# A change to a kernel

A Trainium2 kernel in Tile for eight cores. Each change is traced through the code before it is run; then its result is given, and at the end why.

## The inputs

From the reference program:

~~~python
kernel_name = 'mk_adj_ffn_d1_adj_r2_e09bed'
~~~

The reference program's inputs, by name, type and shape, before any split over the cores:

~~~text
x: bfloat16 [128, 128, 256]
adj: bfloat16 [128, 128]
L0_gnn_Wq: bfloat16 [256, 256]
L0_gnn_bq: bfloat16 [256]
L0_gnn_Wk: bfloat16 [256, 256]
L0_gnn_bk: bfloat16 [256]
L0_gnn_Wv: bfloat16 [256, 256]
L0_gnn_bv: bfloat16 [256]
L0_gnn_Wo: bfloat16 [256, 256]
L0_gnn_bo: bfloat16 [256]
L0_ffn_Wg: bfloat16 [256, 8]
L0_ffn_bg: bfloat16 [8]
L0_ffn_W1: bfloat16 [8, 256, 384]
L0_ffn_b1: bfloat16 [8, 384]
L0_ffn_W2: bfloat16 [8, 384, 256]
L0_ffn_b2: bfloat16 [8, 256]
~~~

## The kernel

This version passes the check below. Parts that the changes do not touch are left out, as marked.

~~~python
import numpy as np
import concourse.bass as bass
from concourse import mybir
from concourse.replica_groups import get_cc_xor_peer_info
BF = mybir.dt.bfloat16
HF = mybir.dt.float16
F32 = mybir.dt.float32
I32 = mybir.dt.int32
U32 = mybir.dt.uint32
ALU = mybir.AluOpType
AF = mybir.ActivationFunctionType
AX = mybir.AxisListType
NB, D, NE, HID = 16, 256, 8, 384
SCALE = float(1.0 / np.sqrt(32.0))
DEN_SCALE = 2.0 ** -14
SEGS = [(0, 10), (10, 16)]
NSEG = len(SEGS)
CAPS = [(b - a) * 128 for a, b in SEGS]
BS = 128
W = D + 4
BIG = 1 << 20
NBLKS = [(2 * 128 * (b - a) - NE) // BS + NE for a, b in SEGS]
NBLK = max(NBLKS)
SEG_OF = [s for s, (a, b) in enumerate(SEGS) for _ in range(a, b)]
CHUNKS = [[(t, t + 2) for t in range(a, b, 2)] for a, b in SEGS]
CHUNK_OF = [(t - t % 2, t - t % 2 + 2) for t in range(NB)]
CLAMPED = "every table entry is clamped on the vector engine to the range given here"
FLAGGED = "the flag is 128 less a sum of 128 zeros and ones"
ROWS = [NE * c + 256 for c in CAPS]
def input_shard_spec():
    return {"x": (("core_a", "core_b", "hbm"), None, None)}
def kernel(tc, ins, outs):
# ... lines 33 to 36 left out
    with contextlib.ExitStack() as st:
        st.enter_context(nc.allow_low_precision(reason="integer-valued indices and counts"))
        cst = st.enter_context(tc.sbuf_pool(name="cst", bufs=1))
        wk = st.enter_context(tc.sbuf_pool(name="wk", bufs=2))
        fk = st.enter_context(tc.sbuf_pool(name="fk", bufs=3))
        ast = st.enter_context(contextlib.ExitStack())
        pa = ast.enter_context(tc.psum_pool(name="pa", bufs=1))
        pn = pa.tile([128, 512], F32, name="pn")
        pxp = pa.tile([128, 2, D], F32, name="pxp")
        ptp = pa.tile([128, 512], HF, name="ptp")
        prr = pn[:, 320:512]
        ast2 = st.enter_context(contextlib.ExitStack())
        pas = ast2.enter_context(tc.psum_pool(name="pas", bufs=1))
        pq = pas.tile([128, 512], F32, name="pq")
        psc = [pas.tile([128, 2, 2, 128], F32, name=f"psc{r}") for r in range(4)]
        x_sb = cst.tile([128, NB, D], BF, name="x_sb")
        wq = cst.tile([128, 2, D], BF, name="wq")
        wkk = cst.tile([128, 2, D], BF, name="wkk")
        wv = cst.tile([128, 2, D], BF, name="wv")
        wo = cst.tile([128, 2, D], BF, name="wo")
        wg = cst.tile([128, 2, NE], BF, name="wg")
        w1 = cst.tile([128, NE * 2 * HID], BF, name="w1")
        w2 = cst.tile([128, NE * 3 * D], BF, name="w2")
        adj = cst.tile([128, 128], BF, name="adj")
        brow = cst.tile([8, 128], BF, name="brow")
        b1r = cst.tile([NE, HID], BF, name="b1r")
        bo_row = cst.tile([1, D], BF, name="bo_row")
        bg_row = cst.tile([128, NE], BF, name="bg_row")
# ... lines 65 to 82 left out
        b2all = cst.tile([128, NE * D], BF, name="b2all")
        zt = cst.tile([128, 2 * W], HF, name="zt")
        nc.vector.memset(zt[:].bitcast(F32), 0.0)
        ztv = zt[:].bitcast(I32).rearrange("p (a w) -> p a w", a=2)
        xn2a = cst.tile([128, NB, W], HF, name="xn2a")
        xn2i = xn2a[:].bitcast(I32)
        xg = [nc.dram_tensor(f"xg{s}", (ROWS[s], W), HF) for s in range(NSEG)]
        yg = [nc.dram_tensor(f"yg{s}", (2 * CAPS[s], D), HF) for s in range(NSEG)]
        def clear(s):
            k = ROWS[s] // 256
            for k0 in range(0, k, 8):
                k1 = min(k, k0 + 8)
                nc.sync.dma_start(out=xg[s][256 * k0:256 * k1, :].rearrange("(k p a) d -> p k (a d)", p=128, a=2),
                                  in_=zt[:].unsqueeze(1).to_broadcast([128, k1 - k0, 2 * W]))
        def late_loads(dep):
            nc.gpsimd.tensor_copy(w1[:, 0:1], dep)
            nc.gpsimd.tensor_copy(w2[:, 0:1], dep)
            nc.gpsimd.tensor_copy(b2all[:, 0:1], dep)
            index_columns()
            clear(0)
            nc.sync.dma_start(out=w1[:].rearrange("p (e c n) -> p e c n", e=NE, c=2), in_=g("ffn_W1").rearrange("e (c p) n -> p e c n", p=128))
            nc.sync.dma_start(out=w2[:].rearrange("p (e c n) -> p e c n", e=NE, c=3), in_=g("ffn_W2").rearrange("e (c p) n -> p e c n", p=128))
            nc.sync.dma_start(out=b2all[:], in_=g("ffn_b2").rearrange("(o e) n -> o (e n)", o=1).to_broadcast([128, NE * D]))
            clear(1)
        idh = cst.tile([128, 128], HF, name="idh")
        idb = cst.tile([128, 128], BF, name="idb")
# ... lines 109 to 112 left out
        mhalf = cst.tile([128, 4], F32, name="mhalf")
        nc.gpsimd.memset(mhalf[:], -0.5)
        row1 = cst.tile([128, 128], HF, name="row1")
        nc.gpsimd.memset(row1[:], 0.0)
        nc.gpsimd.memset(row1[0:1, :], 1.0)
        bo_f = cst.tile([128, D], HF, name="bo_f")
        nc.gpsimd.memset(bo_f[:], 0.0)
        mb = cst.tile([128, 128], BF, name="mb")
        big = 1e9 / SCALE
        nc.vector.tensor_scalar(out=mb[:], in0=adj[:], scalar1=big, scalar2=-big, op0=ALU.mult, op1=ALU.add)
        ones_h = cst.tile([128, 128], HF, name="ones_h")
        nc.gpsimd.memset(ones_h[:], 1.0)
        tri = cst.tile([128, 128], HF, name="tri")
        nc.gpsimd.affine_select(out=tri[:], in_=ones_h[:], pattern=[[1, 128]], compare_op=ALU.is_gt,
                                fill=0.0, base=0, channel_multiplier=-1)
        iota_e = cst.tile([128, NE], F32, name="iota_e")
        iota_i = cst.tile([128, 64], I32, name="iota_i")
        nc.gpsimd.iota(iota_i[:, 0:NE], pattern=[[1, NE]], base=0, channel_multiplier=0)
        nc.vector.tensor_copy(iota_e[:], iota_i[:, 0:NE])
        iota_b = cst.tile([128, NBLK], F32, name="iota_b")
        nc.gpsimd.iota(iota_i[:, 8:8 + NBLK], pattern=[[1, NBLK]], base=0, channel_multiplier=0)
        nc.vector.tensor_copy(iota_b[:], iota_i[:, 8:8 + NBLK])
        iota_p = cst.tile([128, 1], F32, name="iota_p")
# ... lines 136 to 138 left out
        for sg in range(NSEG):
            ebase = cst.tile([128, NE], F32, name=f"ebase{sg}")
            nc.vector.tensor_scalar(out=ebase[:], in0=iota_e[:], scalar1=float(CAPS[sg]), scalar2=None, op0=ALU.mult)
            ebases.append(ebase)
        b256 = cst.tile([128, NBLK], F32, name="b256")
        nc.vector.tensor_scalar(out=b256[:], in0=iota_b[:], scalar1=float(BS), scalar2=None, op0=ALU.mult)
        i256 = cst.tile([128, max(CAPS) // BS], F32, name="i256")
        nc.vector.tensor_scalar(out=i256[:], in0=iota_b[:, 0:max(CAPS) // BS], scalar1=float(BS), scalar2=None, op0=ALU.mult)
        le8 = cst.tile([128, NE, NE], F32, name="le8")
        nc.vector.tensor_tensor(out=le8[:], in0=iota_e[:].unsqueeze(1).to_broadcast([128, NE, NE]),
                                in1=iota_e[:].unsqueeze(2).to_broadcast([128, NE, NE]), op=ALU.is_le)
        bT = cst.tile([128, 8], F32, name="bT")
# ... lines 151 to 153 left out
        bvT = cst.tile([128, 2], BF, name="bvT")
# ... lines 155 to 159 left out
        def index_columns():
            nc.gpsimd.memset(ztv[:, :, 0:1], BIG)
            nc.gpsimd.memset(ztv[:, :, W // 2 - 1:W // 2], BIG)
            for sg, (a, b) in enumerate(SEGS):
                for k, col in ((1, 0), (0, W // 2 - 1)):
                    nc.gpsimd.iota(xn2i[:, a:b, col:col + 1], pattern=[[128, b - a], [0, 1]], base=k * CAPS[sg], channel_multiplier=1)
        x1 = cst.tile([128, NB, D], F32, name="x1")
        oh = cst.tile([128, NB, 2, NE], HF, name="oh")
        posi = cst.tile([128, NB, 2], I32, name="posi")
        gt = cst.tile([128, NB, 2], F32, name="gt")
        mvall = cst.tile([128, NB, 2], F32, name="mvall")
        mxs = cst.tile([128, NB, 8], F32, name="mxs")
        xn = cst.tile([128, NB, D], HF, name="xn")
        v = cst.tile([128, 8, 8, 33], HF, name="v")
        nc.gpsimd.memset(v[:, :, :, 32:33], DEN_SCALE)
        def rstd(mv, n, nm):
            rs = wk.tile([128, n], F32, name="rs" + nm)
            ve = wk.tile([128, n], F32, name="ve" + nm)
            nc.vector.tensor_scalar(out=ve[:], in0=mv[:, :, 1], scalar1=1e-5, scalar2=None, op0=ALU.add)
            nc.gpsimd.tensor_tensor(out=rs[:], in0=ve[:], in1=mhalf[:, 0:n], op=ALU.pow)
            return rs
        mv1, rs1 = {}, {}
        def run(*gs):
            gs = list(gs)
            while gs:
                for x in list(gs):
                    if next(x, 0) == 0:
                        gs.remove(x)
        def seq(*gs):
            for x in gs:
                yield from x
        def ln1_stats(n):
            q, j = n // 4, n % 4
            if j == 0:
                mv1[q] = wk.tile([128, 4, 2], F32, name="mva", bufs=3)
            stt = wk.tile([128, 6], F32, name="stta", bufs=4)
            nc.vector.bn_stats(out=stt[:], in_=x_sb[:, n, :])
            yield 1
            nc.vector.bn_aggr(out=mv1[q][:, j, :], in_=stt[:])
        def ln1_fin(q):
            rs1[q] = rstd(mv1[q], 4, "a")
        def ln1_apply(q):
            for j in range(4):
                nc.vector.tensor_scalar(out=xn[:, 4 * q + j, :], in0=x_sb[:, 4 * q + j, :], scalar1=mv1[q][:, j, 0:1],
                                        scalar2=rs1[q][:, j:j + 1], op0=ALU.subtract, op1=ALU.mult)
                yield 1
        qkv = {}
        def qkv_group(q, bk=None):
            xnT = wk.tile([128, 2, 512], HF, name="xnT")
            qT = wk.tile([128, 2, 512], HF, name="qT")
            kT = wk.tile([128, 2, 512], HF, name="kT")
            qkv[q] = (qT, kT)
            bk = bk or [pq[:]] * 6
            def tr(c):
                for j in range(4):
                    nc.tensor.transpose(ptp[:, 128 * j:128 * j + 128], xn[:, 4 * q + j, 128 * c:128 * c + 128], idh[:])
                nc.vector.tensor_copy(xnT[:, c, :], ptp[:])
            def proj_qk(w, dst, b0, c):
                po = bk[b0 + c]
                for k in range(2):
                    nc.tensor.matmul(po, w[:, k, 128 * c:128 * c + 128], xnT[:, k, :], start=(k == 0), stop=(k == 1))
                nc.scalar.activation(dst[:, c, :], po, AF.Identity, bias=bT[:, b0 + c:b0 + c + 1])
            def proj_v(jj):
                po = bk[4 + jj]
                for j in range(2):
                    for k in range(2):
                        nc.tensor.matmul(po[:, D * j:D * j + D], xnT[:, k, 128 * (2 * jj + j):128 * (2 * jj + j) + 128], wv[:, k, :],
                                         start=(k == 0), stop=(k == 1))
                vs = 4 * (q % 2) + 2 * jj
                nc.scalar.copy(v[:, vs:vs + 2, :, 0:32], po.rearrange("p (j h d) -> p j h d", j=2, h=8))
# ... lines 230 to 232 left out
        def scores(u):
# ... lines 234 to 238 left out
            E_ = wk.tile([128, 4, 2, 2, 128], BF, name="E_")
# ... lines 240 to 251 left out
        def attnv_mm(u, b):
            E_ = Es[u]
            for c in range(2):
                for r in range(4):
                    h = 4 * c + r
                    nc.tensor.matmul(nm[:, h, :], E_[:, r, b, c, :], v[:, (2 * u + b) % 8, h, :], start=True, stop=True)
        def attnv_n(u, b):
            if b == 0:
                ans[u] = wk.tile([128, 2, 8, 32], HF, name="an")
            rec = wk.tile([128, 8], F32, name="rec")
            nc.vector.reciprocal(rec[:], nm[:, :, 32])
            nc.vector.scalar_tensor_tensor(out=ans[u][:, b], in0=nm[:, :, 0:32], scalar=DEN_SCALE,
                                           in1=rec[:].unsqueeze(2).to_broadcast([128, 8, 32]), op0=ALU.mult, op1=ALU.mult)
        mv2s, xn2s, rss, aTs = {}, {}, {}, {}
        tpj = ptp[:].rearrange("p (j c n) -> p j c n", j=2, c=2)
        def proj_t(u):
            an = ans[u]
            for j in range(2):
                for c in range(2):
                    nc.tensor.transpose(tpj[:, j, c, :], an[:, j, 4 * c:4 * c + 4, :].rearrange("p h d -> p (h d)"), idh[:])
        def proj_e(u):
            aT = wk.tile([128, 2, 2, 128], HF, name="aT")
            nc.vector.tensor_copy(aT[:], tpj)
            aTs[u] = aT
        def proj_x(u):
            nc.tensor.matmul(pxp[:], idb[:], x_sb[:, 2 * u:2 * u + 2, :], start=True, stop=False, skip_group_check=True)
            nc.tensor.matmul(pxp[:], row1[:], bo_f[:].unsqueeze(1).to_broadcast([128, 2, D]), start=False, stop=False, skip_group_check=True)
        def proj_o(u):
            aT = aTs.pop(u)
            for j in range(2):
                for c in range(2):
                    nc.tensor.matmul(pxp[:, j, :], aT[:, j, c, :], wo[:, c, :], start=False, stop=(j == 1 and c == 1), skip_group_check=True)
            nc.scalar.copy(x1[:, 2 * u:2 * u + 2, :], pxp[:])
        def ln2_stats(u):
            mv = mvall[:, 2 * u:2 * u + 2, :]
            mv2s[u] = mv
            stt = wk.tile([128, 2, 6], F32, name="sttb")
            for j in range(2):
                nc.vector.bn_stats(out=stt[:, j, :], in_=x1[:, 2 * u + j, :])
                yield 1
            for j in range(2):
                nc.vector.bn_aggr(out=mv[:, j, :], in_=stt[:, j, :])
                yield 1
            rss[u] = rstd(mv, 2, "b")
        def ln2_apply(u):
            mv, rs = mv2s.pop(u), rss.pop(u)
            xn2 = xn2a[:, 2 * u:2 * u + 2, 2:2 + D]
            for j in range(2):
                nc.vector.tensor_scalar(out=xn2[:, j, :], in0=x1[:, 2 * u + j, :], scalar1=mv[:, j, 0:1],
                                        scalar2=rs[:, j:j + 1], op0=ALU.subtract, op1=ALU.mult)
            xn2s[u] = xn2
        def route_t(u):
            xn2 = xn2s[u]
            tp = ptp[:].rearrange("p (c j n) -> p c j n", c=2, j=2)
            for c in range(2):
                for j in range(2):
                    nc.tensor.transpose(tp[:, c, j, :], xn2[:, j, 128 * c:128 * c + 128], idh[:])
        def route_e(u):
            xn2T = wk.tile([128, 2, 256], HF, name="xn2T")
            nc.vector.tensor_copy(xn2T[:], ptp[:].rearrange("p (c n) -> p c n", c=2))
            xn2s[u, "T"] = xn2T
        def route_r(u):
            xn2T = xn2s.pop((u, "T"))
            rp = pxp[:, 0, 0:16].rearrange("p (j e) -> p j e", j=2)
            for j in range(2):
                for c in range(2):
                    nc.tensor.matmul(rp[:, j, :], xn2T[:, c, 128 * j:128 * j + 128], wg[:, c, :],
                                     start=(c == 0), stop=(c == 1), skip_group_check=True)
        acc_prev = [None]
        As = {}
        def route_top(u):
            t = 2 * u
            rp = pxp[:, 0, 0:16].rearrange("p (j e) -> p j e", j=2)
            s = wk.tile([128, 2, NE], F32, name="s")
            nc.vector.tensor_tensor(out=s[:], in0=rp, in1=bg_row[:].unsqueeze(1).to_broadcast([128, 2, NE]), op=ALU.add)
            yield 1
            ix = wk.tile([128, 2, 8], U32, name="ix")
# ... lines 329 to 334 left out
            ixf = wk.tile([128, 2, 2], F32, name="ixf")
# ... lines 336 to 340 left out
            A = wk.tile([128, 2, NE], HF, name="A")
            nc.vector.tensor_tensor(out=A[:], in0=oh[:, t:t + 2, 0, :], in1=oh[:, t:t + 2, 1, :], op=ALU.add)
            As[u] = A
        def route_rank(u):
            t = 2 * u
            A = As.pop(u)
            rk = prr[:, 0:16].rearrange("p (j e) -> p j e", j=2)
            first = t == SEGS[SEG_OF[t]][0]
            for j in range(2):
                nc.tensor.matmul(rk[:, j, :], tri[:], A[:, j, :], start=True, stop=(first and j == 0), skip_group_check=True)
                if not first:
                    nc.tensor.matmul(rk[:, j, :], ones_h[:], acc_prev[0][:], start=False, stop=(j == 0), skip_group_check=True)
                if j == 1:
                    nc.tensor.matmul(rk[:, j, :], ones_h[:], A[:, 0, :], start=False, stop=True, skip_group_check=True)
            acc = wk.tile([128, NE], HF, name="acc", bufs=3)
            nc.vector.tensor_tensor(out=acc[:], in0=A[:, 0, :], in1=A[:, 1, :], op=ALU.add)
            if not first:
                nc.vector.tensor_tensor(out=acc[:], in0=acc[:], in1=acc_prev[0][:], op=ALU.add)
            acc_prev[0] = acc
        def route_pos(u):
            t = 2 * u
            rk = prr[:, 0:16].rearrange("p (j e) -> p j e", j=2)
            rkb = wk.tile([128, 2, NE], F32, name="rkb")
            nc.vector.tensor_tensor(out=rkb[:], in0=rk, in1=ebases[SEG_OF[t]][:].unsqueeze(1).to_broadcast([128, 2, NE]), op=ALU.add)
            yield 1
            tmp = wk.tile([128, 2, 2, NE], F32, name="tmp")
            nc.vector.tensor_tensor(out=tmp[:], in0=oh[:, t:t + 2], in1=rkb[:].unsqueeze(2).to_broadcast([128, 2, 2, NE]), op=ALU.mult)
            yield 1
            nc.vector.tensor_reduce(out=posi[:, t:t + 2, :], in_=tmp[:], axis=AX.X, op=ALU.add)
        def scatter(u, j):
            t = 2 * u
            seg = SEG_OF[t]
            for k, c0 in ((0, 2), (1, 0)):
                inst = nc.gpsimd.indirect_dma_start(
                    out=xg[seg][:, :], out_offset=bass.IndirectOffsetOnAxis(ap=posi[:, t + j, k:k + 1], axis=0),
                    in_=xn2a[:, t + j, c0:c0 + D + 2], in_offset=None, element_offset=c0)
                tc.declare_no_dep(inst.ins, group=f"sc{seg}", reason="scatters write distinct rows")
                tc.add_to_no_dep_group(f"sc{seg}", inst.ins)
        def gates(seg):
            a, b = SEGS[seg]
            TPS = b - a
            d12 = wk.tile([128, TPS], F32, name=f"d12{seg}", bufs=1)
            nc.vector.tensor_tensor(out=d12[:], in0=mxs[:, a:b, 1], in1=mxs[:, a:b, 0], op=ALU.subtract)
            ge = wk.tile([128, TPS], F32, name=f"ge{seg}", bufs=1)
            nc.scalar.activation(ge[:], d12[:], AF.Exp)
            gp = wk.tile([128, TPS], F32, name=f"gp{seg}", bufs=1)
            nc.vector.tensor_scalar(out=gp[:], in0=ge[:], scalar1=1.0, scalar2=None, op0=ALU.add)
            nc.vector.reciprocal(gt[:, a:b, 0], gp[:])
            nc.vector.tensor_tensor(out=gt[:, a:b, 1], in0=gt[:, a:b, 0], in1=ge[:], op=ALU.mult)
        def table(seg, tabs):
            cp = prr[:, 32:40]
            nc.tensor.matmul(cp, ones_h[:], acc_prev[0][:], start=True, stop=True, skip_group_check=True)
            n256, NBLK, CAP = CAPS[seg] // BS, NBLKS[seg], CAPS[seg]
            gtm = wk.tile([128, NE, n256], F32, name=f"gtm{seg}", bufs=1)
            nc.vector.tensor_tensor(out=gtm[:], in0=cp.unsqueeze(2).to_broadcast([128, NE, n256]),
                                    in1=i256[:, 0:n256].unsqueeze(1).to_broadcast([128, NE, n256]), op=ALU.is_gt)
            nbk = wk.tile([128, NE], F32, name="nbk")
            nc.vector.tensor_reduce(out=nbk[:], in_=gtm[:], axis=AX.X, op=ALU.add)
            lm = wk.tile([128, NE, NE], F32, name="lm")
            nc.vector.tensor_tensor(out=lm[:], in0=le8[:], in1=nbk[:].unsqueeze(1).to_broadcast([128, NE, NE]), op=ALU.mult)
            ends = wk.tile([128, NE], F32, name="ends")
            nc.vector.tensor_reduce(out=ends[:], in_=lm[:], axis=AX.X, op=ALU.add)
            geb = wk.tile([128, NBLK, NE], F32, name=f"geb{seg}", bufs=1)
            nc.vector.tensor_tensor(out=geb[:], in0=iota_b[:, 0:NBLK].unsqueeze(2).to_broadcast([128, NBLK, NE]),
                                    in1=ends[:].unsqueeze(1).to_broadcast([128, NBLK, NE]), op=ALU.is_ge)
            ebk = wk.tile([128, NBLK], F32, name=f"ebk{seg}", bufs=1)
            nc.vector.tensor_reduce(out=ebk[:], in_=geb[:], axis=AX.X, op=ALU.add)
            voff = wk.tile([128, NE], F32, name="voff")
            nc.vector.tensor_scalar(out=voff[:], in0=nbk[:], scalar1=-float(BS), scalar2=float(CAP), op0=ALU.mult, op1=ALU.add)
            nc.vector.tensor_tensor(out=geb[:], in0=geb[:], in1=voff[:].unsqueeze(1).to_broadcast([128, NBLK, NE]), op=ALU.mult)
            off = wk.tile([128, NBLK], F32, name=f"off{seg}", bufs=1)
            nc.vector.tensor_reduce(out=off[:], in_=geb[:], axis=AX.X, op=ALU.add)
            nc.vector.tensor_tensor(out=off[:], in0=off[:], in1=b256[:, 0:NBLK], op=ALU.add)
            tbl = wk.tile([1, 3, NBLK], I32, name=f"tbl{seg}", bufs=1)
            nc.vector.tensor_scalar(out=tbl[:, 0, :], in0=off[0:1, :], scalar1=float(NE * CAP), scalar2=None, op0=ALU.min)
            nc.vector.tensor_scalar(out=tbl[:, 1, :], in0=ebk[0:1, :], scalar1=float(NE - 1), scalar2=768.0, op0=ALU.min, op1=ALU.mult)
            nc.vector.tensor_scalar(out=tbl[:, 2, :], in0=ebk[0:1, :], scalar1=float(NE - 1), scalar2=float(D), op0=ALU.min, op1=ALU.mult)
            ohb = wk.tile([NE, NBLK], BF, name=f"ohb{seg}", bufs=1)
            nc.vector.tensor_scalar(out=ohb[:], in0=ebk[0:NE, :], scalar1=iota_p[0:NE, :], scalar2=None, op0=ALU.is_equal)
            yield 1
            bps = prr[:, 48:48 + 3 * NBLK].rearrange("p (c b) -> p c b", c=3)
            for c in range(3):
                nc.tensor.matmul(bps[:, c, :], b1r[:, 128 * c:128 * c + 128], ohb[:], start=True, stop=True, skip_group_check=True)
            yield 1
            bias = wk.tile([128, 3, NBLK], F32, name=f"bias{seg}", bufs=1)
            nc.vector.tensor_copy(bias[:], bps)
            _, offs = nc.values_load_multi_w_load_instructions(tbl[0:1, 0, :], engines=[mybir.EngineType.SP], min_val=0, max_val=NE * CAP,
                skip_runtime_bounds_check_because=CLAMPED)
            tabs.append((offs, tbl, bias))
            yield 1
            gates(seg)
        def table_regs(offs, tbl, bias, eng=mybir.EngineType.DVE):
            _, wofs = nc.values_load_multi_w_load_instructions(tbl[0:1, 1, :], engines=[mybir.EngineType.PE], min_val=0, max_val=(NE - 1) * 768,
                skip_runtime_bounds_check_because=CLAMPED)
            _, eids = nc.values_load_multi_w_load_instructions(tbl[0:1, 2, :], engines=[eng], min_val=0, max_val=(NE - 1) * D,
                skip_runtime_bounds_check_because=CLAMPED)
            return offs, wofs, eids, bias
        xTs, hTs, dis = {}, {}, {}
        xbs = {}
        def blk_ld(seg, b, offs):
            xb = fk.tile([128, W], HF, name=f"xb{seg}", bufs=8 if seg == 0 else NBLKS[1])
            nc.sync.dma_start(out=xb[:], in_=xg[seg][bass.ds(offs[b], BS), :])
            xbs[seg, b] = xb
        def blk_x(pf, tbufs, seg, b, offs, wofs, eids, bias):
            xb = xbs.pop((seg, b))
            tp = pf.tile([128, 2, 128], HF, name="tpb", bufs=tbufs)
            for c in range(2):
                nc.tensor.transpose(tp[:, c, :], xb[:, 2 + 128 * c:130 + 128 * c], idh[:])
            xT = fk.tile([128, 2, 128], HF, name="xT", bufs=5)
            nc.vector.tensor_copy(xT[:], tp[:])
            xi = xb[:].bitcast(I32)
            di = fk.tile([128, 1], I32, name="di", bufs=6)
            nc.vector.scalar_tensor_tensor(out=di[:], in0=xi[:, 0:1], scalar=float(BIG), in1=xi[:, W // 2 - 1:W // 2],
                                           op0=ALU.subtract, op1=ALU.add)
            xTs[seg, b] = xT
            dis[seg, b] = di
        def dyn(w, base, reg, n):
            return w[:, base:base + (NE - 1) * 768 + n][:, bass.ds(reg, n)]
        def blk_h(pf, hbufs, seg, b, offs, wofs, eids, bias):
            xT = xTs.pop((seg, b))
            ps = pf.tile([128, 3, 128], F32, name="ps1", bufs=hbufs)
            for c in range(3):
                for k in range(2):
                    nc.tensor.matmul(ps[:, c, :], dyn(w1, k * HID + 128 * c, wofs[b], 128), xT[:, k, :],
                                     start=(k == 0), stop=(k == 1))
            hT = fk.tile([128, 3, 128], HF, name="hT", bufs=4)
            for c in range(3):
                nc.scalar.activation(hT[:, c, :], ps[:, c, :], AF.Gelu, bias=bias[:, c, b:b + 1])
            hTs[seg, b] = hT
        def blk_y(pf, ybufs, seg, b, offs, wofs, eids, bias):
            hT = hTs.pop((seg, b))
            yp = pf.tile([128, D], F32, name="yp", bufs=ybufs)
            for c in range(3):
                nc.tensor.matmul(yp[:], hT[:, c, :], dyn(w2, c * D, wofs[b], D), start=(c == 0), stop=(c == 2 and seg == 0))
            yb = fk.tile([128, D], HF, name="yb", bufs=8)
            if seg == 0:
                nc.vector.tensor_tensor(out=yb[:], in0=yp[:], in1=b2all[:, bass.ds(eids[b], D)], op=ALU.add)
            else:
                nc.tensor.matmul(yp[:], row1[:], b2all[:, bass.ds(eids[b], D)], start=False, stop=True)
                nc.scalar.copy(yb[:], yp[:])
            inst = nc.gpsimd.indirect_dma_start(
                out=yg[seg][:, :], out_offset=bass.IndirectOffsetOnAxis(ap=dis.pop((seg, b))[:], axis=0),
                in_=yb[:], in_offset=None, bounds_check=2 * CAPS[seg] - 1, oob_is_err=False)
            tc.declare_no_dep(inst.ins, group=f"yc{seg}", reason="every token's two results are distinct rows")
            tc.add_to_no_dep_group(f"yc{seg}", inst.ins)
        def blocks(pf, bufs, seg, b0, b1, tab, lead=2):
            for i in range(b0, b1 + lead):
                if seg == 0 and i == b0:
                    for b in range(b0, min(b0 + 7, b1)):
                        blk_ld(seg, b, tab[0])
                elif seg == 0 and i + 6 < b1:
                    blk_ld(seg, i + 6, tab[0])
                if i < b1:
                    blk_x(pf, bufs[0], seg, i, *tab)
                if b0 <= i - lead + 1 < b1:
                    blk_h(pf, bufs[1], seg, i - lead + 1, *tab)
                if b0 <= i - lead < b1:
                    blk_y(pf, bufs[2], seg, i - lead, *tab)
                    yield 1
        obs = {}
        ysd = {}
        def fetch(c0, c1):
            seg = SEG_OF[c0]
            a = c0 - SEGS[seg][0]
            rows = yg[seg][:, :].rearrange("(k t p) d -> k p t d", k=2, p=128)
            ysd[c0] = []
            for k in range(2):
                y = fk.tile([128, c1 - c0, D], HF, name=f"y{k}", bufs=4)
                (nc.scalar if seg else nc.sync).dma_start(out=y[:], in_=rows[k][:, a:a + c1 - c0, :])
                ysd[c0].append(y)
        def combine(t):
            c0, c1 = CHUNK_OF[t]
            if t == c0:
                obs[c0] = x_sb[:, c0:c1, :]
            ys = ysd[c0]
            nc.vector.scalar_tensor_tensor(out=x1[:, t, :], in0=ys[0][:, t - c0, :], scalar=gt[:, t, 0:1], in1=x1[:, t, :],
                                           op0=ALU.mult, op1=ALU.add)
            nc.vector.scalar_tensor_tensor(out=obs[c0][:, t - c0, :], in0=ys[1][:, t - c0, :], scalar=gt[:, t, 1:2], in1=x1[:, t, :],
                                           op0=ALU.mult, op1=ALU.add)
            if t == c1 - 1:
                send(c0)
        def send(c0):
            dst, recv = landing[c0], sems[c0]
            for arm in tc.SwitchCoreId([mybir.EngineType.Pool]):
                rank = arm.logical % 8
                if rank:
                    peer = get_cc_xor_peer_info(arm.logical, rank, node_id_4=arm.node_id_4)
                    cc.remote_dma(dst[:, rank - 1], obs[c0], remote_sem=recv, pid=peer.peer_pid, routing_id=peer.peer_routing_id,
                                  dma_engine_mask=peer.peer_dma_mask)
                else:
                    cc.wait_entry_barrier(synchronizes=[dst[:]])
                    inc = 0
# ... lines 533 to 536 left out
        def store(c0, c1):
            for arm in tc.SwitchCoreId([mybir.EngineType.SP]):
                if arm.logical % 8 == 0:
                    for r in range(8):
                        src = landing[c0][:, r - 1] if r else obs[c0]
                        nc.sync.dma_start(out=out[16 * r + c0:16 * r + c1].rearrange("b t d -> t b d"), in_=src)
        def attention_flag():
            ok = wk.tile([128, NB], F32, name="ok", bufs=1)
            nc.vector.tensor_scalar(out=ok[:], in0=mvall[:, :, 1], scalar1=1e30, scalar2=None, op0=ALU.is_lt)
            okm = wk.tile([128, 1], HF, name="okm", bufs=1)
            nc.vector.tensor_reduce(out=okm[:], in_=ok[:], axis=AX.X, op=ALU.min)
            nc.tensor.matmul(prr[:, 160:161], ones_h[:], okm[:], start=True, stop=True, skip_group_check=True)
            fl = wk.tile([1, 1], I32, name="fl", bufs=1)
            nc.vector.tensor_scalar(out=fl[:], in0=prr[0:1, 160:161], scalar1=-1.0, scalar2=128.0, op0=ALU.mult, op1=ALU.add)
            return fl
        def exact_path():
            for sg in range(NSEG):
                clear(sg)
                n = 2 * CAPS[sg] // 256
                ztz = wk.tile([128, 2, 512], HF, name="qT")
                nc.vector.memset(ztz[:].bitcast(F32), 0.0)
                nc.sync.dma_start(out=yg[sg][:, :].rearrange("(k p a) d -> p k (a d)", p=128, a=2),
                                  in_=ztz[:, 0:1, :].to_broadcast([128, n, 512]))
            nc.vector.memset(gt[:], 0.0)
            b1T = wk.tile([128, 3, NE], F32, name="b1T", bufs=1)
            if True:
                bk = [pn, ptp, pxp]
                pt = bk[1][:, 0:256].rearrange("p (c n) -> p c n", c=2)
                ptb = bk[1][:].bitcast(BF)[:, 0:256]
                pp = bk[0][:, 0:256].rearrange("p (c n) -> p c n", c=2)
                pS = bk[0][:, 256:384]
# ... lines 568 to 570 left out
                idf = wk.tile([128, 128], F32, name="idf", bufs=1)
# ... lines 572 to 575 left out
                with tc.For_i(0, NB, 1) as i:
                    at = lambda t: t[:, bass.ds(i, 1), :].rearrange("p o d -> p (o d)")
                    xi = wk.tile([128, 2, 512], HF, name="xnT")
                    nc.vector.tensor_copy(xi[:, 0, 0:D], at(xn))
                    for c in range(2):
                        nc.tensor.transpose(pt[:, c, :], xi[:, 0, 128 * c:128 * c + 128], idh[:])
                    xT = fk.tile([128, 2, 128], HF, name="xT", bufs=5)
                    nc.vector.tensor_copy(xT[:], pt)
                    qk = []
                    for w, nm_, b0 in ((wq, "qT", 0), (wkk, "kT", 2)):
                        tf = wk.tile([128, 2, 512], HF, name=nm_)
                        f = tf[:].rearrange("p c n -> p (c n)").bitcast(F32)[:, 0:256].rearrange("p (c n) -> p c n", c=2)
                        for c in range(2):
                            for k in range(2):
                                nc.tensor.matmul(pp[:, c, :], w[:, k, 128 * c:128 * c + 128], xT[:, k, :], start=(k == 0), stop=(k == 1))
                            nc.scalar.activation(f[:, c, :], pp[:, c, :], AF.Identity, bias=bT[:, b0 + c:b0 + c + 1])
                        qk.append(f)
                    vt = wk.tile([128, 2, 8, 32], HF, name="an")
                    vf = vt[:].rearrange("p a h d -> p (a h d)").bitcast(F32)
                    for k in range(2):
                        nc.tensor.matmul(po, xT[:, k, :], wv[:, k, :], start=(k == 0), stop=(k == 1))
                    nc.vector.tensor_copy(vf, po)
                    sA = wk.tile([128, 4, 2, 2, 128], BF, name="E_")
                    sf = sA[:].rearrange("p a b c n -> p (a b c n)").bitcast(F32)
                    sB = wk.tile([128, 4, 2, 2, 128], BF, name="E_")
                    pf_ = sB[:].rearrange("p a b c n -> p (a b c n)").bitcast(F32)
                    mx = wk.tile([128, 3, 8], F32, name="mxx")
                    for h in range(8):
                        c, r = h // 4, h % 4
                        sh = sf[:, 128 * h:128 * h + 128]
                        nc.tensor.matmul(pS, qk[0][32 * r:32 * r + 32, c, :], qk[1][32 * r:32 * r + 32, c, :], start=True, stop=True)
                        nc.vector.tensor_tensor(out=sh, in0=pS, in1=mb[:], op=ALU.add)
                        nc.vector.tensor_reduce(out=mx[:, 0, h:h + 1], in_=sh, axis=AX.X, op=ALU.max)
                        nc.vector.tensor_scalar(out=sh, in0=sh, scalar1=mx[:, 0, h:h + 1], scalar2=None, op0=ALU.subtract)
                        nc.scalar.activation(sh, sh, AF.Exp, scale=SCALE)
                        nc.vector.tensor_reduce(out=mx[:, 1, h:h + 1], in_=sh, axis=AX.X, op=ALU.add)
                        nc.vector.reciprocal(mx[:, 2, h:h + 1], mx[:, 1, h:h + 1])
                        nc.vector.tensor_scalar(out=sh, in0=sh, scalar1=mx[:, 2, h:h + 1], scalar2=None, op0=ALU.mult)
                        nc.tensor.transpose(pT, sh, idf[:])
                        nc.vector.tensor_copy(pf_[:, 128 * h:128 * h + 128], pT)
                        nc.tensor.matmul(po[:, 32 * h:32 * h + 32], pf_[:, 128 * h:128 * h + 128], vf[:, 32 * h:32 * h + 32],
                                         start=True, stop=True, skip_group_check=True)
                    av = wk.tile([128, 2, 2, 128], BF, name="aT")
                    nc.vector.tensor_copy(av[:, 0].rearrange("p c n -> p (c n)"), po)
                    for c in range(2):
                        nc.tensor.transpose(ptb[:, 128 * c:128 * c + 128], av[:, 0, c, :], idb[:])
                    nc.vector.tensor_copy(av[:, 1].rearrange("p c n -> p (c n)"), ptb[:, 0:256])
                    nc.tensor.matmul(py, row1[:], bo_f[:], start=True, stop=False)
                    for c in range(2):
                        nc.tensor.matmul(py, av[:, 1, c, :], wo[:, c, :], start=False, stop=(c == 1))
                    nc.vector.tensor_tensor(out=at(x1), in0=py, in1=at(x_sb), op=ALU.add)
                    stt = wk.tile([128, 6], F32, name="stx")
                    nc.vector.bn_stats(out=stt[:], in_=at(x1))
                    mv = wk.tile([128, 1, 2], F32, name="mvx")
                    nc.vector.bn_aggr(out=mv[:, 0, :], in_=stt[:])
                    rs = rstd(mv, 1, "x")
                    xn2 = fk.tile([128, D], HF, name="yb", bufs=8)
                    nc.vector.tensor_scalar(out=xn2[:], in0=at(x1), scalar1=mv[:, 0, 0:1], scalar2=rs[:], op0=ALU.subtract, op1=ALU.mult)
                    for c in range(2):
                        nc.tensor.transpose(pt[:, c, :], xn2[:, 128 * c:128 * c + 128], idh[:])
                    x2T = fk.tile([128, 2, 128], HF, name="xT", bufs=5)
                    nc.vector.tensor_copy(x2T[:], pt)
                    for k in range(2):
                        nc.tensor.matmul(po[:, 0:NE], x2T[:, k, :], wg[:, k, :], start=(k == 0), stop=(k == 1))
                    lg = wk.tile([128, NE], F32, name="lgx")
                    nc.vector.tensor_tensor(out=lg[:], in0=po[:, 0:NE], in1=bg_row[:], op=ALU.add)
                    m8 = wk.tile([128, NE], F32, name="m8x")
                    nc.vector.max(out=m8[:], in_=lg[:])
                    ix = wk.tile([128, NE], U32, name="ixx")
                    nc.vector.max_index(out=ix[:], in_max=m8[:], in_values=lg[:])
                    ixf = wk.tile([128, 2], F32, name="ixfx")
                    nc.vector.tensor_copy(ixf[:], ix[:, 0:2])
                    gg = wk.tile([128, 3], F32, name="ggx")
                    nc.vector.tensor_tensor(out=gg[:, 0:1], in0=m8[:, 1:2], in1=m8[:, 0:1], op=ALU.subtract)
                    nc.scalar.activation(gg[:, 1:2], gg[:, 0:1], AF.Exp)
                    nc.vector.tensor_scalar(out=gg[:, 2:3], in0=gg[:, 1:2], scalar1=1.0, scalar2=None, op0=ALU.add)
                    nc.vector.reciprocal(gg[:, 0:1], gg[:, 2:3])
                    nc.vector.tensor_tensor(out=gg[:, 1:2], in0=gg[:, 0:1], in1=gg[:, 1:2], op=ALU.mult)
                    we = wk.tile([128, 2, NE], F32, name="wex")
                    for k in range(2):
                        nc.vector.tensor_scalar(out=we[:, k, :], in0=iota_e[:], scalar1=ixf[:, k:k + 1], scalar2=gg[:, k:k + 1],
                                                op0=ALU.is_equal, op1=ALU.mult)
                    nc.vector.tensor_tensor(out=we[:, 0, :], in0=we[:, 0, :], in1=we[:, 1, :], op=ALU.add)
                    for e in range(NE):
                        hT = fk.tile([128, 3, 128], HF, name="hT", bufs=4)
                        for c in range(3):
                            for k in range(2):
                                o = e * 768 + k * HID + 128 * c
                                nc.tensor.matmul(pS, w1[:, o:o + 128], x2T[:, k, :], start=(k == 0), stop=(k == 1))
                            nc.scalar.activation(hT[:, c, :], pS, AF.Gelu, bias=b1T[:, c, e:e + 1])
                        for c in range(3):
                            o = e * 768 + c * D
                            nc.tensor.matmul(py, hT[:, c, :], w2[:, o:o + D], start=(c == 0), stop=(c == 2))
                        yt = wk.tile([128, 2, 8, 32], HF, name="an")
                        yf = yt[:].rearrange("p a h d -> p (a h d)").bitcast(F32)
                        nc.vector.tensor_tensor(out=yf, in0=py, in1=b2all[:, D * e:D * e + D], op=ALU.add)
                        nc.vector.scalar_tensor_tensor(out=at(x1), in0=yf, scalar=we[:, 0, e:e + 1], in1=at(x1), op0=ALU.mult, op1=ALU.add)
        for i in range(14):
            nc.tensor.matmul(pq[:], zt[:, 0:128], zt[:, 0:512], start=True, stop=True)
        run(*[ln1_stats(n) for n in range(4)])
        ln1_fin(0)
        run(ln1_apply(0))
        ms = st.enter_context(contextlib.ExitStack())
        ms.enter_context(tc.manual_schedule(engines={mybir.EngineType.PE, mybir.EngineType.Activation, mybir.EngineType.DVE, mybir.EngineType.Pool}))
        bank = lambda t: t[:].rearrange("p b c n -> p (b c n)")
        g0 = qkv_group(0, [pq[:], pn[:], pxp[:].rearrange("p a n -> p (a n)"), bank(psc[3]), pq[:], pn[:]])
        for i, f in enumerate(g0[:6]):
            f()
            if i == 2:
                late_loads(qkv[0][0][:, 0, 0:1])
        scores(0)
        for f in g0[6:]:
            f()
        run(*[ln1_stats(n) for n in range(4, 8)])
        ln1_fin(1)
        run(*[ln1_stats(n) for n in range(8, 12)])
        run(ln1_apply(1))
        ln1_fin(2)
        mkqkv = lambda gq: qkv_group(gq, [pq[:], pn[:], pq[:], pq[:], pn[:], pq[:]]) if gq < NB // 4 else [lambda: None] * 8
        pcn = mkqkv(1)
        for f in pcn[:3]:
            f()
        tabs, gens = [], []
        NPRE = 12
        NU = NB // 2
        pc = []
        nop = lambda: None
        def step(lst):
            for ge in list(lst):
                if next(ge, 0) == 0:
                    lst.remove(ge)
        none = lambda: iter(())
        for u in range(NU + 3):
            if u == NU:
                ms.close()
                ast2.close()
            gq = u // 2 + 1
            even = u % 2 == 0
# ... lines 714 to 741 left out
            if live(u - 2):
                route_t(u - 2)
            run(route_pos(u - 3) if live(u - 3) else none(), ln2_stats(u - 1) if live(u - 1) else none())
            if live(u - 2):
                route_e(u - 2)
            if live(u - 3):
                scatter(u - 3, 0)
                scatter(u - 3, 1)
            (pcn[3] if even else pc[6])()
            if live(u - 2):
                route_r(u - 2)
            (pcn[4] if even else pc[7])()
            fill = none()
            if not even and gq + 2 < NB // 4:
                fill = seq(*[ln1_stats(4 * (gq + 2) + i) for i in range(4)])
            elif even and gq + 1 < NB // 4:
                fill = ln1_apply(gq + 1)
            run(route_top(u - 2) if live(u - 2) else none(), fill)
            if not even and gq + 2 < NB // 4:
                ln1_fin(gq + 2)
            (pcn[5] if even else pcn[2])()
            if live(u - 3) and any(2 * (u - 3) + 2 == b for _, b in SEGS):
                gens.append(table(SEG_OF[2 * (u - 3)], tabs))
            step(gens)
        while gens:
            step(gens)
        flag = attention_flag()
        tabs[0] = table_regs(*tabs[0])
        bad = nc.values_load(flag[0:1, 0:1], min_val=0, max_val=128, skip_runtime_bounds_check_because=FLAGGED)
        pf = ast2.enter_context(tc.psum_pool(name="pf", bufs=1, reuse_waits="tile"))
        FB = (1, 2, 2)
        run(blocks(pf, FB, 0, 0, NPRE, tabs[0]))
        with tc.If(bad > 0):
            exact_path()
        ms = st.enter_context(contextlib.ExitStack())
        ms.enter_context(tc.manual_schedule(engines={mybir.EngineType.PE, mybir.EngineType.Activation, mybir.EngineType.DVE, mybir.EngineType.Pool, mybir.EngineType.SP}))
        nxt = 0
        for i, _ in enumerate(blocks(pf, FB, 0, NPRE, NBLKS[0], tabs[0], 3)):
            while i >= 3 and nxt < min(NBLKS[1], 2 * (i - 2)):
                blk_ld(1, nxt, tabs[1][0])
                nxt += 1
        for b in range(nxt, NBLKS[1]):
            blk_ld(1, b, tabs[1][0])
        tabs[1] = table_regs(*tabs[1], eng=mybir.EngineType.PE)
        firsts = [a for ch in CHUNKS for a, _ in ch]
        landing = {a: cst.tile([128, 7, b - a, D], BF, name=f"ev{a}") for ch in CHUNKS for a, b in ch}
        cc = st.enter_context(tc.collective(replica_groups=[list(range(8))], shared_outs=[landing[a][:] for a in firsts], sems=len(firsts)))
        sems = dict(zip(firsts, cc.sems))
        done = []
        def steps(seg):
            chs = CHUNKS[seg]
            for c in chs[:2]:
                fetch(*c)
            yield 1
            for i, c in enumerate(chs):
                if i + 2 < len(chs):
                    fetch(*chs[i + 2])
                for t in range(*c):
                    combine(t)
                    yield 1
                done.append(c)
        prev = steps(0)
        for b, _ in enumerate(blocks(pf, FB, 1, 0, NBLKS[1], tabs[1], 3)):
            if b > 0 and next(prev, 0) == 0 or len(done) > 1:
                if done:
                    store(*done.pop(0))
        run(prev)
        ms.close()
        for _ in steps(1):
            if done:
                store(*done.pop(0))
        while done:
            store(*done.pop(0))
~~~

## The check

Each version is built for the chip and then run in the instruction-level simulator with its race detector on. The run must end, and the outputs must be finite and agree with the reference within bounds. A version can fail by a data race, a semaphore race, a deadlock, NaN or inf, wrong values, a read of memory that it has not written, or a refusal by the build. The simulator fills memory that was never written with NaN and refuses most reads of bytes that still belong to an earlier tile. Tile gives a tile its slot at its first write; tiles of one tag take their slots in the order in which the code first writes them, while other ready work may be reordered; a deadlock over slots is found when the kernel is built.

## Change 1, to the kernel above

~~~diff
--- before.py
+++ after.py
@@ -435,19 +435,20 @@
             _, eids = nc.values_load_multi_w_load_instructions(tbl[0:1, 2, :], engines=[eng], min_val=0, max_val=(NE - 1) * D,
                 skip_runtime_bounds_check_because=CLAMPED)
             return offs, wofs, eids, bias
-        xTs, hTs, dis = {}, {}, {}
+        xTs, hTs, dis, pfs = {}, {}, {}, []
         xbs = {}
         def blk_ld(seg, b, offs):
             xb = fk.tile([128, W], HF, name=f"xb{seg}", bufs=8 if seg == 0 else NBLKS[1])
             nc.sync.dma_start(out=xb[:], in_=xg[seg][bass.ds(offs[b], BS), :])
             xbs[seg, b] = xb
-        def blk_x(pf, tbufs, seg, b, offs, wofs, eids, bias):
+        def blk_x(tp, seg, b, offs, wofs, eids, bias):
             xb = xbs.pop((seg, b))
-            tp = pf.tile([128, 2, 128], HF, name="tpb", bufs=tbufs)
+            if tp is None:
+                tp = pfs[0].tile([128, 2, 128], HF, name="tpb")[:]
             for c in range(2):
                 nc.tensor.transpose(tp[:, c, :], xb[:, 2 + 128 * c:130 + 128 * c], idh[:])
             xT = fk.tile([128, 2, 128], HF, name="xT", bufs=5)
-            nc.vector.tensor_copy(xT[:], tp[:])
+            nc.vector.tensor_copy(xT[:], tp)
             xi = xb[:].bitcast(I32)
             di = fk.tile([128, 1], I32, name="di", bufs=6)
             nc.vector.scalar_tensor_tensor(out=di[:], in0=xi[:, 0:1], scalar=float(BIG), in1=xi[:, W // 2 - 1:W // 2],
@@ -456,9 +457,10 @@
             dis[seg, b] = di
         def dyn(w, base, reg, n):
             return w[:, base:base + (NE - 1) * 768 + n][:, bass.ds(reg, n)]
-        def blk_h(pf, hbufs, seg, b, offs, wofs, eids, bias):
+        def blk_h(ps, seg, b, offs, wofs, eids, bias):
             xT = xTs.pop((seg, b))
-            ps = pf.tile([128, 3, 128], F32, name="ps1", bufs=hbufs)
+            if ps is None:
+                ps = pfs[0].tile([128, 3, 128], F32, name="ps1", bufs=2)[:]
             for c in range(3):
                 for k in range(2):
                     nc.tensor.matmul(ps[:, c, :], dyn(w1, k * HID + 128 * c, wofs[b], 128), xT[:, k, :],
@@ -467,35 +469,38 @@
             for c in range(3):
                 nc.scalar.activation(hT[:, c, :], ps[:, c, :], AF.Gelu, bias=bias[:, c, b:b + 1])
             hTs[seg, b] = hT
-        def blk_y(pf, ybufs, seg, b, offs, wofs, eids, bias):
+        def blk_y(yp, seg, b, offs, wofs, eids, bias):
             hT = hTs.pop((seg, b))
-            yp = pf.tile([128, D], F32, name="yp", bufs=ybufs)
+            if yp is None:
+                yp = pfs[0].tile([128, D], F32, name="yp", bufs=2)[:]
             for c in range(3):
-                nc.tensor.matmul(yp[:], hT[:, c, :], dyn(w2, c * D, wofs[b], D), start=(c == 0), stop=(c == 2 and seg == 0))
+                nc.tensor.matmul(yp, hT[:, c, :], dyn(w2, c * D, wofs[b], D), start=(c == 0), stop=(c == 2 and seg == 0))
             yb = fk.tile([128, D], HF, name="yb", bufs=8)
             if seg == 0:
-                nc.vector.tensor_tensor(out=yb[:], in0=yp[:], in1=b2all[:, bass.ds(eids[b], D)], op=ALU.add)
+                nc.vector.tensor_tensor(out=yb[:], in0=yp, in1=b2all[:, bass.ds(eids[b], D)], op=ALU.add)
             else:
-                nc.tensor.matmul(yp[:], row1[:], b2all[:, bass.ds(eids[b], D)], start=False, stop=True)
-                nc.scalar.copy(yb[:], yp[:])
+                nc.tensor.matmul(yp, row1[:], b2all[:, bass.ds(eids[b], D)], start=False, stop=True)
+                nc.scalar.copy(yb[:], yp)
             inst = nc.gpsimd.indirect_dma_start(
                 out=yg[seg][:, :], out_offset=bass.IndirectOffsetOnAxis(ap=dis.pop((seg, b))[:], axis=0),
                 in_=yb[:], in_offset=None, bounds_check=2 * CAPS[seg] - 1, oob_is_err=False)
             tc.declare_no_dep(inst.ins, group=f"yc{seg}", reason="every token's two results are distinct rows")
             tc.add_to_no_dep_group(f"yc{seg}", inst.ins)
-        def blocks(pf, bufs, seg, b0, b1, tab, lead=2):
-            for i in range(b0, b1 + lead):
-                if seg == 0 and i == b0:
-                    for b in range(b0, min(b0 + 7, b1)):
+        wide = []
+        def blocks(seg, tab, lead=3):
+            n = NBLKS[seg]
+            for i in range(n + lead):
+                if seg == 0:
+                    for b in range(0 if i == 0 else i + 6, min(i + 7, n)):
                         blk_ld(seg, b, tab[0])
-                elif seg == 0 and i + 6 < b1:
-                    blk_ld(seg, i + 6, tab[0])
-                if i < b1:
-                    blk_x(pf, bufs[0], seg, i, *tab)
-                if b0 <= i - lead + 1 < b1:
-                    blk_h(pf, bufs[1], seg, i - lead + 1, *tab)
-                if b0 <= i - lead < b1:
-                    blk_y(pf, bufs[2], seg, i - lead, *tab)
+                if i < n:
+                    blk_x(ptp[:, 0:256].rearrange("p (c n) -> p c n", c=2) if wide and i % 2 else None, seg, i, *tab)
+                if 0 <= i - lead + 1 < n:
+                    b = i - lead + 1
+                    blk_h(pn[:, 0:384].rearrange("p (c n) -> p c n", c=3) if wide and b % 3 == 2 else None, seg, b, *tab)
+                if 0 <= i - lead < n:
+                    b = i - lead
+                    blk_y(pxp[:, 0, :] if wide and b % 3 == 2 else None, seg, b, *tab)
                     yield 1
         obs = {}
         ysd = {}
@@ -558,6 +563,11 @@
                 nc.sync.dma_start(out=yg[sg][:, :].rearrange("(k p a) d -> p k (a d)", p=128, a=2),
                                   in_=ztz[:, 0:1, :].to_broadcast([128, n, 512]))
             nc.vector.memset(gt[:], 0.0)
+            for xb in xbs.values():
+                for col in (0, W // 2 - 1):
+                    nc.vector.memset(xb[:].bitcast(I32)[:, col:col + 1], BIG)
+            for di in dis.values():
+                nc.vector.memset(di[:], BIG)
             b1T = wk.tile([128, 3, NE], F32, name="b1T", bufs=1)
             if True:
                 bk = [pn, ptp, pxp]
@@ -579,8 +589,8 @@
                     nc.vector.tensor_copy(xi[:, 0, 0:D], at(xn))
                     for c in range(2):
                         nc.tensor.transpose(pt[:, c, :], xi[:, 0, 128 * c:128 * c + 128], idh[:])
-                    xT = fk.tile([128, 2, 128], HF, name="xT", bufs=5)
-                    nc.vector.tensor_copy(xT[:], pt)
+                    xT = wk.tile([128, 2, 256], HF, name="xn2T")[:, :, 0:128]
+                    nc.vector.tensor_copy(xT, pt)
                     qk = []
                     for w, nm_, b0 in ((wq, "qT", 0), (wkk, "kT", 2)):
                         tf = wk.tile([128, 2, 512], HF, name=nm_)
@@ -629,12 +639,12 @@
                     mv = wk.tile([128, 1, 2], F32, name="mvx")
                     nc.vector.bn_aggr(out=mv[:, 0, :], in_=stt[:])
                     rs = rstd(mv, 1, "x")
-                    xn2 = fk.tile([128, D], HF, name="yb", bufs=8)
-                    nc.vector.tensor_scalar(out=xn2[:], in0=at(x1), scalar1=mv[:, 0, 0:1], scalar2=rs[:], op0=ALU.subtract, op1=ALU.mult)
+                    xn2 = wk.tile([128, 2, 2, 128], HF, name="aT")[:].rearrange("p a c n -> p (a c n)")[:, 0:D]
+                    nc.vector.tensor_scalar(out=xn2, in0=at(x1), scalar1=mv[:, 0, 0:1], scalar2=rs[:], op0=ALU.subtract, op1=ALU.mult)
                     for c in range(2):
                         nc.tensor.transpose(pt[:, c, :], xn2[:, 128 * c:128 * c + 128], idh[:])
-                    x2T = fk.tile([128, 2, 128], HF, name="xT", bufs=5)
-                    nc.vector.tensor_copy(x2T[:], pt)
+                    x2T = wk.tile([128, 2, 256], HF, name="xn2T")[:, :, 0:128]
+                    nc.vector.tensor_copy(x2T, pt)
                     for k in range(2):
                         nc.tensor.matmul(po[:, 0:NE], x2T[:, k, :], wg[:, k, :], start=(k == 0), stop=(k == 1))
                     lg = wk.tile([128, NE], F32, name="lgx")
@@ -657,7 +667,7 @@
                                                 op0=ALU.is_equal, op1=ALU.mult)
                     nc.vector.tensor_tensor(out=we[:, 0, :], in0=we[:, 0, :], in1=we[:, 1, :], op=ALU.add)
                     for e in range(NE):
-                        hT = fk.tile([128, 3, 128], HF, name="hT", bufs=4)
+                        hT = wk.tile([128, 2, 512], HF, name="xnT")[:].rearrange("p c n -> p (c n)")[:, 0:384].rearrange("p (c n) -> p c n", c=3)
                         for c in range(3):
                             for k in range(2):
                                 o = e * 768 + k * HID + 128 * c
@@ -768,16 +778,17 @@
         flag = attention_flag()
         tabs[0] = table_regs(*tabs[0])
         bad = nc.values_load(flag[0:1, 0:1], min_val=0, max_val=128, skip_runtime_bounds_check_because=FLAGGED)
-        pf = ast2.enter_context(tc.psum_pool(name="pf", bufs=1, reuse_waits="tile"))
-        FB = (1, 2, 2)
-        run(blocks(pf, FB, 0, 0, NPRE, tabs[0]))
-        with tc.If(bad > 0):
-            exact_path()
-        ms = st.enter_context(contextlib.ExitStack())
-        ms.enter_context(tc.manual_schedule(engines={mybir.EngineType.PE, mybir.EngineType.Activation, mybir.EngineType.DVE, mybir.EngineType.Pool, mybir.EngineType.SP}))
+        pf = st.enter_context(tc.psum_pool(name="pf", bufs=1, reuse_waits="tile"))
+        pfs.append(pf)
         nxt = 0
-        for i, _ in enumerate(blocks(pf, FB, 0, NPRE, NBLKS[0], tabs[0], 3)):
-            while i >= 3 and nxt < min(NBLKS[1], 2 * (i - 2)):
+        for i, _ in enumerate(blocks(0, tabs[0])):
+            if i == NPRE:
+                with tc.If(bad > 0):
+                    exact_path()
+                ms = st.enter_context(contextlib.ExitStack())
+                ms.enter_context(tc.manual_schedule(engines={mybir.EngineType.PE, mybir.EngineType.Activation, mybir.EngineType.DVE, mybir.EngineType.Pool, mybir.EngineType.SP}))
+                wide.append(1)
+            while i >= NPRE + 3 and nxt < min(NBLKS[1], 2 * (i - NPRE - 2)):
                 blk_ld(1, nxt, tabs[1][0])
                 nxt += 1
         for b in range(nxt, NBLKS[1]):
@@ -801,7 +812,7 @@
                     yield 1
                 done.append(c)
         prev = steps(0)
-        for b, _ in enumerate(blocks(pf, FB, 1, 0, NBLKS[1], tabs[1], 3)):
+        for b, _ in enumerate(blocks(1, tabs[1])):
             if b > 0 and next(prev, 0) == 0 or len(done) > 1:
                 if done:
                     store(*done.pop(0))
~~~

### Trace

1. Hunks in order.
 - `pfs` list added beside `xTs, hTs, dis`.
 - `blk_x` takes `tp`, either None (tag `tpb` from `pfs[0]`, 1 slot) or a given view.
 - `blk_h` takes `ps` (tag `ps1`, 2 slots, or a view).
 - `blk_y` takes `yp` (tag `yp`, 2 slots, or a view).
 - `blocks` loses `pf, bufs, b0, b1`. It runs all `NBLKS[seg]` with lead 3 and passes views of `ptp`, `pn`, `pxp` when `wide` is set.
 - `exact_path` gains memsets of the pending `xbs` and `dis`.
 - Inside its loop, `xT`/`x2T` move to `wk` tag `xn2T`, `xn2` to tag `aT`, and `hT` to tag `xnT`.
 - `pf` enters `st` instead of `ast2`. The first two block runs merge into one, with the `If` and the second manual schedule placed at yield 12.
 - The segment 1 call changes its signature.

2. PSUM banks. `pn` is 512 F32 = 2048 bytes, `pxp` is 2·256·4 = 2048, and `ptp` is 1024 padded to a bank, so three banks stay open in `ast`. `pq` and `psc0..3` took five, and `ast2.close()` at `u == NU` frees them. `pf` needs `tpb` 1 + `ps1` 2 (1536 bytes each, padded) + `yp` 2 = 5. Total 8 of 8. `pf` on `st` is closed in reverse order, before `pa`; nothing printed closes `ast` earlier.

3. Counts. `NBLKS[0] = 2552 // 128 + 8 = 19 + 8 = 27`; `NBLKS[1] = 1528 // 128 + 8 = 19`. In `blocks(0)`, `i` runs 0..29. A yield occurs for `i - 3` in 0..26, so 27 yields, and enumerate index k is reached at inner `i = k + 3`. Loads: at `i = 0`, `range(0, 7)` gives 0..6; at `i = 1`, `range(7, 8)`; at `i = 20`, block 26; at `i = 21`, `range(27, 27)` is empty. Every block is loaded once before `xbs.pop`. Seven are waiting when `blk_x(i)` starts, against 8 slots.

4. State at the `If`. Index 12 means inner `i = 15`: loads are issued through 21, `blk_x` through 15, `blk_h` through 13, `blk_y` through 12. Pending: `xb0` for 16..21 (6 of 8), `xT` 14 and 15 (2 of 5), `hT` 13 (1 of 4), `di` 13, 14, 15 (3 of 6), and no `yb` awaiting its first write. Can something before the `If` need a slot freed only after it? Load 21 reuses the slot of block 13, whose transposes and `di` come at `i = 13`, before the `If`. `tpb` of 15 needs the copy of 14. No cycle.

5. Does the exact path take slots that pending tiles hold? Its `fk` tiles `xT`, `yb`, `hT` are exactly those replaced. The new tags: `xn2T` with shape `[128, 2, 256]` HF, `aT` with 512 two-byte elements, `xnT` with 1024 two-byte elements. All match the shapes of the existing users, so `wk` does not grow. The `xn2T` user in `route_e` ended with `route_r`, and `aT` with `proj_o`. Per iteration `xn2T` holds `xT`, then `x2T`: 2 slots. `aT` holds `av`, then `xn2`. `xnT` holds `xi`, then eight `hT`, each dead once the `w2` matmuls have read it. None waits on a tile first written later.

6. Are the new views right in shape? `xn2` is `[128, 512][:, 0:256]`, sliced into two 128-column transposes. `hT` is the first 384 of 1024 viewed as `(c n)` with c = 3, so `hT[:, c, :]` is 128 wide. `xT[:, k, :]` is a 128-wide row with step 256 between k. Contents and dtype (HF) are as before. `nc.vector.tensor_copy(xT, pt)` takes an access pattern where `xT[:]` was given; both are SBUF writes by the vector engine.

7. Semantics if `bad > 0`. Blocks 13..26 must not write `yg[0]`. Pending `di` 13..15 become `BIG`, above `2 * 1280 - 1 = 2559`, and `oob_is_err=False` drops them. Pending `xb` 16..21 get `BIG` in I32 columns 0 and 129; `di = BIG - BIG + BIG = BIG`, dropped. Blocks 22..26 and segment 1 are loaded after `clear(sg)`, whose `zt` carries `BIG` in the same two columns through `ztv`. Block 12 and earlier scattered before the zeroing DMA of `yg`; those are tracked accesses, and the no-dep group covers only scatters among themselves. `gt` is zeroed, so even then the gates multiply zeros. The memset of I32 with 1048576 is the value already used on `ztv`. `dis` still holds only unconsumed entries, since `blk_y` pops.

8. Does `xbs` contain segment 1 tiles at that point? The loop issuing `blk_ld(1, ...)` needs `i >= NPRE + 3 = 15`; at index 12 it has none. At 15 the limit is `2 * 1 = 2`; at 26 it is `min(19, 24) = 19`. The `xb1` tag has 19 slots, so every load has its own.

9. Wide views. `wide.append(1)` runs after the `If`, so `exact_path`'s own use of `pn`, `ptp`, `pxp` precedes. First trip, `i = 16`: `blk_x(16)` uses `tpb`; `blk_h(14)`: 14 % 3 = 2, so `pn[:, 0:384]`; `blk_y(13)` uses `yp`. At `i = 17`: x in `ptp`, h 15 in `ps1`, y 14 in `pxp[:, 0, :]`. Last, `i = 29`: y 26, 26 % 3 = 2, in `pxp`.

10. Does `pn[:, 0:384]` destroy live data in `prr = pn[:, 320:512]`? Counts at `prr` 0:16 and 32:40 were consumed by `route_pos` and `table`. `bps` at 48 onward was copied to `bias` before `while gens` ended. The flag at `prr` 160 (column 480) was read into `fl`. All are vector reads of tile `pn`, so the later matmul has a tracked order after them. `pxp` held `x1` and router results, read by scalar and vector; `ptp` by `tensor_copy`. Closed.

11. Accumulation bits. `start` clears the bits of the whole bank on the 32-partition quadrants that the output touches. In `pn` the three c-groups run one after the other, each closed at `k == 1`, so a later clear leaves finished data intact. `pxp[:, 0, :]` carries a single group of 256 columns, closed at c = 2 or by the `row1` matmul for segment 1. Nothing else writes that bank meanwhile. `ptp` takes HF transposes of 128 contiguous elements from even starts, so each 4-byte pair is aligned. The Trainium skill states that such transposes then land element by element.

12. Bank conflicts. PE writes `pn` for block 17 while scalar reads `pn` for 14? These are accesses of the same tile, so Tile emits the wait; tiles live at the same time have different banks. Within block 14, gelu of c = 0 against matmuls of c = 2 in the same bank is likewise serialised by the bank-level tracking that covered `ps1`.

13. Engine order under the manual schedule. PE: x(i), h(i-2), y(i-3). DVE: copy(i), `di`(i), add(i-3), combines. ACT: gelu(i-2), for segment 1 also copy(i-3). Each waits only on earlier list entries: x(i) on copy(i-2) or the earlier `tpb` user, h on the gelu three blocks back for `pn`, y on the add or copy three blocks back for `pxp`. Slots at lead 3: `xT` 3 of 5, `hT` 2 of 4, `di` 4 of 6. No cycle.

14. SP order: `blk_ld(0, i+6)`, then segment 1 loads, then fetches and stores. The interleaving of segment 1 loads falls at blocks 15..26 as before. Registers `offs`, `wofs`, `eids` for segment 0 come from `table_regs` before the generator is made; `tabs[1]` is replaced before `blocks(1, tabs[1])`. Part of `send` and part of `exact_path` are not printed, and the diff does not touch the missing lines.

15. Weighing. No certain fault was met. The riskiest new accesses are tiles live across the `If` and `pn[:, 0:384]` over `prr`. The first is closed by the slot counts of step 4 together with the moved tags; the second by `tensor_copy(bias[:], bps)` and the `fl` read preceding. The residual risk is the builder's treatment of tiles live across the conditional. The forecast is a pass.

Verdict before the run: it passes the check (chance of passing: 81 in 100).

### Result

The version passed the check.

## Why change 1 passed

A near version deadlocked:

~~~text
concourse.bass_interp.DeadlockException: Deadlock detected!
Tile hT_2352 (needed by I-2140, BassTileConditionalBlock from kernel.py::786) is waiting for a slot of tag 'hT' (without tag= or offset=, a tile's tag is its name) of pool 'fk' (bufs=4); only 1 of that tag's slots is held (by hT_2127), but this control-flow block can't start until as many are free as its body uses.
If the tiles on a line above must be live at the same time, raise bufs= for their tag or give some of them another tag.
Core 0, ins I-2483, InstDMACopy from kernel.py::442 deadlocked waiting for instruction I-2146, InstDMACopy from kernel.py::95 to complete in instruction I-2483
[cut]
~~~

From that version to this one:

~~~diff
--- before.py
+++ after.py
@@ -590,6 +590,6 @@
                     for c in range(2):
                         nc.tensor.transpose(pt[:, c, :], xi[:, 0, 128 * c:128 * c + 128], idh[:])
-                    xT = fk.tile([128, 2, 128], HF, name="xT", bufs=5)
-                    nc.vector.tensor_copy(xT[:], pt)
+                    xT = wk.tile([128, 2, 256], HF, name="xn2T")[:, :, 0:128]
+                    nc.vector.tensor_copy(xT, pt)
                     qk = []
                     for w, nm_, b0 in ((wq, "qT", 0), (wkk, "kT", 2)):
@@ -640,10 +640,10 @@
                     nc.vector.bn_aggr(out=mv[:, 0, :], in_=stt[:])
                     rs = rstd(mv, 1, "x")
-                    xn2 = fk.tile([128, D], HF, name="yb", bufs=8)
-                    nc.vector.tensor_scalar(out=xn2[:], in0=at(x1), scalar1=mv[:, 0, 0:1], scalar2=rs[:], op0=ALU.subtract, op1=ALU.mult)
+                    xn2 = wk.tile([128, 2, 2, 128], HF, name="aT")[:].rearrange("p a c n -> p (a c n)")[:, 0:D]
+                    nc.vector.tensor_scalar(out=xn2, in0=at(x1), scalar1=mv[:, 0, 0:1], scalar2=rs[:], op0=ALU.subtract, op1=ALU.mult)
                     for c in range(2):
                         nc.tensor.transpose(pt[:, c, :], xn2[:, 128 * c:128 * c + 128], idh[:])
-                    x2T = fk.tile([128, 2, 128], HF, name="xT", bufs=5)
-                    nc.vector.tensor_copy(x2T[:], pt)
+                    x2T = wk.tile([128, 2, 256], HF, name="xn2T")[:, :, 0:128]
+                    nc.vector.tensor_copy(x2T, pt)
                     for k in range(2):
                         nc.tensor.matmul(po[:, 0:NE], x2T[:, k, :], wg[:, k, :], start=(k == 0), stop=(k == 1))
@@ -668,5 +668,5 @@
                     nc.vector.tensor_tensor(out=we[:, 0, :], in0=we[:, 0, :], in1=we[:, 1, :], op=ALU.add)
                     for e in range(NE):
-                        hT = fk.tile([128, 3, 128], HF, name="hT", bufs=4)
+                        hT = wk.tile([128, 2, 512], HF, name="xnT")[:].rearrange("p c n -> p (c n)")[:, 0:384].rearrange("p (c n) -> p c n", c=3)
                         for c in range(3):
                             for k in range(2):
~~~

The easiest break is the `If` placed at yield 12 inside the running generator. At inner `i = 15`, `blk_h(13)` has written an `hT` that `blk_y(13)` reads only at `i = 16`, after the `If`. The message gives the deciding rule: a control-flow block "can't start until as many are free as its body uses".

In the near version the body takes `hT = fk.tile([128, 3, 128], HF, name="hT", bufs=4)` in `for e in range(NE)`, eight tiles per trip over four slots. One slot is held by `hT_2127`, block 13's by the count above, and three are free; the message says that this is too few, so the body's demand is all four. The holder is freed only by work behind the block, so three free slots never become four.

This version takes `hT` from `wk` tag `xnT`; it also moves `xT`, `x2T` and `xn2` out of `fk`, though the message names only `hT`. Its earlier users, `xnT` in `qkv_group`, are finished before the `If`, so nothing live holds that tag and the block can start.

The kernel before the change also used tag `hT` in the body. There `run(blocks(pf, FB, 0, 0, NPRE, tabs[0]))` drained every block first, leaving no `hT` waiting for a reader.

That the `bad > 0` arm gives right values with blocks pending is likely, but that arm is not shown to have been run.

On a chip. No chip run of this version is shown, and a pass in the simulator leaves that open.

The trace in hindsight. The forecast was right. Step 5 decided it, by asking whether the exact path takes slots that pending tiles hold; step 4 counted the one pending `hT`. Neither states the rule that a block needs its whole demand for new tiles free before it starts.

Step 14 is false: "The interleaving of segment 1 loads falls at blocks 15..26". `2 * (i - NPRE - 2)` is 18 at index 23 and 20 at 24, so `nxt` reaches 19 at index 24: the loads fall at 15..24.

The pass settles the doubt in step 15 about tiles live across the conditional: they are accepted where the body does not need their slots. Step 10 does not cover `nm`, whose definition is left out.

To carry over. When a conditional is moved into a running pipeline, list the tiles still awaiting a reader at that point and check, tag by tag, that the block's body can have all the slots that its own new tiles use free at once, since work that runs after the block cannot release them.
